# A change to a kernel

A Trainium2 kernel in raw Bass. Each change is traced through the code before it is run; then its result is given, and at the end why.

## The inputs

From the reference program:

~~~python
kernel_name = 'mk_seq_postln_d1_jaxref_r4_48e3b0'
~~~

The reference program's inputs, by name, type and shape:

~~~text
L0_attn_x: float32 [1, 2048, 512]
L0_attn_w_q: float32 [512, 512]
L0_attn_w_k: float32 [512, 512]
L0_attn_w_v: float32 [512, 512]
L0_attn_w_o: float32 [512, 512]
L0_ffn_w_gate: int8 [512, 2048]
L0_ffn_w_up: int8 [512, 2048]
L0_ffn_w_down: int8 [2048, 512]
L0_ffn_s_gate: float32 [2048]
L0_ffn_s_up: float32 [2048]
L0_ffn_s_down: float32 [512]
~~~

## The kernel

This version passes the check below. Parts that the changes do not touch are left out, as marked.

~~~python
from contextlib import ExitStack
import concourse.bass as bass
from concourse import mybir
ALU = mybir.AluOpType
ACT = mybir.ActivationFunctionType
AX_X = mybir.AxisListType.X
F32 = mybir.dt.float32
F32R = mybir.dt.float32r
BF16 = mybir.dt.bfloat16
I8 = mybir.dt.int8
I32 = mybir.dt.int32
P = 128
T = 2048
C = 512
INTER = 2048
HD = 32
KC = C // P
HG = P // HD
G = C // P
BLK = 512
NB = T // BLK
TB = BLK // P
QGRP = 128
SCALE = float(HD) ** -0.5
# ... lines 25 to 27 left out
MROW = 3 * HD
# ... lines 29 to 31 left out
QSTEPS = 3
def quantize_tile(dve, nc, raw, quant, sign, small, step, base, sign_done, nth, signs):
    nc.vector.tensor_reduce(small[:, 0:4], raw.rearrange("p (g c) -> p g c", c=QGRP), AX_X, ALU.add,
                            apply_absolute_value=True).then_inc(step, 1)
    dve.wait_ge(step, base + 1)
    nc.vector.tensor_scalar(small[:, 4:8], small[:, 0:4], 1.0 / QGRP, W_EPS, ALU.mult, ALU.max).then_inc(step, 1)
    dve.wait_ge(step, base + 2)
    dve.wait_ge(sign_done, nth)
    for g in range(C // QGRP):
        cols = slice(g * QGRP, (g + 1) * QGRP)
        last = nc.vector.tensor_scalar(quant[:, cols], quant[:, cols], small[:, 4 + g:5 + g], None, ALU.is_gt)
    last.then_inc(step, 1)
    dve.wait_ge(step, base + 3)
    for g in range(C // QGRP):
        cols = slice(g * QGRP, (g + 1) * QGRP)
        last = nc.vector.scalar_tensor_tensor(quant[:, cols], quant[:, cols], small[:, 4 + g:5 + g], sign[:, cols],
                                              ALU.mult, ALU.mult)
    last.then_inc(signs, 1)
def project_program(nc, x, w_qkv, w_o, rope, parts, v_all, wo_hi, wo_lo, ident, spare):
    NT = 3 * G
    NP = 2 * G + TB
    NR = 2 * G
    with ExitStack() as ctx:
        def sb(name, shape, dt):
            return ctx.enter_context(nc.sbuf_tensor("pj_" + name, shape, dt))
        def sem(name):
            return ctx.enter_context(nc.semaphore("pj_" + name))
        wt_hi = sb("wt_hi", [P, NT, KC, P], F32R)
        wt_lo = sb("wt_lo", [P, NT, KC, P], F32R)
        w_raw = spare[:, 0, :].rearrange("p (j c) -> p j c", c=C)
        w_q = spare[:, 1:3, :].rearrange("p a (j s c) -> p (a j) s c", s=2, c=C)
        w_small = sb("w_small", [P, 4, 8], F32)
        x_nat = sb("x_nat", [P, TB, C], F32)
        xt_hi = sb("xt_hi", [P, KC, BLK], F32R)
        xt_lo = sb("xt_lo", [P, KC, BLK], F32R)
        rope_t = sb("rope_t", [P, 2, BLK], F32)
        proj = sb("proj", [P, 2, BLK], F32)
        turned = sb("turned", [P, 2, BLK], F32)
        by_cos = sb("by_cos", [P, 2, BLK], F32)
        rotated = sb("rotated", [P, 2, BLK], F32)
        split = sb("split", [P, 4, 2, BLK], F32R)
        ps_t = ctx.enter_context(nc.psum_tensor("pj_ps_t", [P, KC, BLK], F32))
        ps_o = ctx.enter_context(nc.psum_tensor("pj_ps_o", [P, 4, BLK], F32))
        ident_zero, ident_ready, passed = sem("ident_zero"), sem("ident_ready"), sem("passed")
        w_loaded, w_sign, wo_sign = [sem(f"w_loaded{j}") for j in range(4)], sem("w_sign"), sem("wo_sign")
        w_step, w_signs, w_sub, w_ste = sem("w_step"), sem("w_signs"), sem("w_sub"), sem("w_ste")
        w_turned, w_hi_done, w_lo_done = sem("w_turned"), sem("w_hi_done"), sem("w_lo_done")
        wo_loaded, wo_step, wo_signs, wo_sub, wo_ste = (
            sem("wo_loaded"), sem("wo_step"), sem("wo_signs"), sem("wo_sub"), sem("wo_ste"))
        wo_turned, wo_hi_done, wo_lo_done = sem("wo_turned"), sem("wo_hi_done"), sem("wo_lo_done")
        x_loaded, rope_loaded = sem("x_loaded"), sem("rope_loaded")
        x_turned, x_hi_done, x_lo_done = sem("x_turned"), sem("x_hi_done"), sem("x_lo_done")
        prod_ready, prod_copied = sem("prod_ready"), sem("prod_copied")
        turn_done, cos_done, sin_done, rope_done = sem("turn_done"), sem("cos_done"), sem("sin_done"), sem("rope_done")
        split_hi, split_lo, stored = sem("split_hi"), sem("split_lo"), [sem(f"stored{i}") for i in range(4)]
# ... lines 87 to 112 stand in the diff
                def load_wo(b):
                    sp.wait_ge(wo_ste, b + O1)
                    sp.dma_start(w_raw[:, 0, :], w_o[b]).then_inc(wo_loaded, 16)
                def load_rope(b):
                    sp.wait_ge(rope_done, b * NR + R2)
                    sp.dma_start(rope_t[:], rope[b]).then_inc(rope_loaded, 16)
                def body(b, last):
                    for i in range(NR):
                        if i == 4 and not last:
                            load_x(b + 1)
                            load_wo(b + 1)
                        sp.wait_ge(split_lo, b * NR + (O4 + i + 1))
# ... lines 125 to 133 stand in the diff
                body(NB - 1, True)
                for s in stored:
                    sp.wait_ge(s, 16 * (NB * NR // 4 + 1))
            @block.gpsimd
            def _(pool):
                def straight_through(j, signs, sub, n, ste):
                    pool.wait_ge(signs, n)
                    nc.gpsimd.tensor_tensor(w_q[:, j, 1, :], w_q[:, j, 0, :], w_raw[:, j, :],
                                            ALU.subtract).then_inc(sub, 1)
                    pool.wait_ge(sub, n)
                    nc.gpsimd.tensor_tensor(w_q[:, j, 0, :], w_raw[:, j, :], w_q[:, j, 1, :],
                                            ALU.add).then_inc(ste, 1)
                pool.sem_inc(w_ste, W4)
                pool.sem_inc(wo_ste, O1)
                pool.sem_inc(split_lo, O4)
                nc.gpsimd.memset(ident[:], 0.0).then_inc(ident_zero, 1)
# ... lines 150 to 189 stand in the diff
                        pe.wait_ge(x_lo_done, b * KC + (k + 1))
                        for t in range(TB):
# ... lines 192 to 303 stand in the diff
def unit_width(b, unit):
    return BLK if unit[3] < b else (unit[2] + 1) * P
AU = [len(units(b)) for b in range(NB)]
KT = [TB * (b + 1) for b in range(NB)]
NA, NK = sum(AU), sum(KT)
CUM_K = [sum(KT[:b]) for b in range(NB + 1)]
RING = 4
S3 = 3
U3 = 3
HOLD = 8.0
MAXIMA = (2, 3, 0, 1)
ORDINAL = {m: n for n, m in enumerate(MAXIMA)}
def block_tiles(b):
    full, diagonal = KT[b] - TB, TB
    return sorted(range(KT[b]), key=lambda i: i if i < full else (i - full + 0.5) * full / diagonal - 0.5 if full else i)
TILES = [(b, i) for b in range(NB) for i in block_tiles(b)]
DIAGONAL = [i >= KT[b] - TB for b, i in TILES]
LAST_USE = {c: max(t for t, (b, i) in enumerate(TILES) if i // TB == c) for c in range(NB)}
FIRST_USE = {c: min(t for t, (b, i) in enumerate(TILES) if i // TB == c) for c in range(NB)}
def first_query(t):
    b, i = TILES[t]
    return max(0, i - (KT[b] - TB)) * P
def masks_until(t):
    return 2 * sum(DIAGONAL[:t + 1])
def pass_order(last):
    SIGNAL, LOAD = 0.2, 5.0
    scores = [("scores", t, j) for t in range(NK) for j in range(HG)]
    maxima = []
    for m in MAXIMA[:2] if last else MAXIMA:
        maxima += [("max", m, u) for u in range(AU[m])] + [("turn", m)]
    products = []
    for t in range(NK):
        products += [("sums", t), ("values", t)]
        if t + 1 in CUM_K:
            products[-1:] = [("fold", TILES[t][0]), ("values", t), ("copy", TILES[t][0])]
    order = []
    pe = act = vector = pool = 0.0
    score_free, unit_free = [0.0] * S3, [0.0] * U3
    at = {("placed", 0): 0.0, ("placed", 1): 0.0, ("loaded", 2, 0): 0.0, ("loaded", 3, 0): LOAD, "turned": 0.0}
    chain, waiting, added, folds = 0.0, None, set(), set()
    later = []
    never = 1e9
    def width(t):
        return 1 - first_query(t) / BLK
    while scores or maxima or products:
        while later and later[0][0] <= max(vector, pe):
            vector = max(vector, later[0][0]) + 0.8
            order.append(later.pop(0)[1])
# ... lines 352 to 370 left out
        if products:
            kind, t = products[0]
            ready = 0.0
            if kind == "sums" or kind == "values" and t in added:
                ready = at.get(("mask", t) if DIAGONAL[t] else ("exp", t, HG - 1), never)
                if t in CUM_K:
                    ready = max(ready, at["turned"])
            elif kind == "fold":
                ready = chain
            starts.append((ready, 2, products))
        chosen = min(((max(pe, r + SIGNAL), rank), n) for n, (r, rank, _) in enumerate(starts))
# ... lines 382 to 385 left out
        kind, t = step[0:2]
        if kind == "turn":
# ... lines 388 to 391 left out
        elif kind == "max":
# ... lines 393 to 402 left out
        elif kind == "scores":
# ... lines 404 to 411 left out
            elif step[2] == HG - 1 and t not in CUM_K and not DIAGONAL[t] and t < CUM_K[b + 1] - 3:
                start = max(act + SIGNAL, chain)
                by_vector, by_pool = max(vector, start) + 2.6, max(pool, start) + 5.1
                name, done = ("vector", by_vector) if soon > act + 3 and by_vector <= by_pool else ("gpsimd", by_pool)
                if b in folds:
                    take = done <= act + HOLD
                else:
                    take = ("sums", waiting) in products and done <= at["exp", waiting, HG - 1] + HOLD
                if take:
                    order.append(("add", t, None if b in folds else waiting, name))
                    added |= {t} if b in folds else {t, waiting}
                    folds.add(b)
                    chain, waiting = done + SIGNAL, None
                    if name == "vector":
                        vector = done
                    else:
                        pool = done
# ... lines 429 to 432 left out
        elif kind == "copy":
            vector = max(vector, pe + SIGNAL) + 0.6
            act = max(act, pe + SIGNAL) + 0.5
            at["turned"] = max(vector, act)
            later += [(vector + 0.7, ("invert", t)), (vector + 1.4, ("scale", t))]
        elif kind == "fold":
            pe += 1.03
            chain = pe + SIGNAL
        else:
            pe += 0.17 + 0.86 * width(t)
            if kind == "values":
# ... lines 444 to 447 left out
def add_numbers(order):
    numbers = {}
    for n, (_, t, before, _) in enumerate([step for step in order if step[0] == "add"], 1):
# ... lines 451 to 454 left out
def attention_program(nc, parts, y_all, v_all, ident):
    with ExitStack() as ctx:
        def sb(name, shape, dt):
            return ctx.enter_context(nc.sbuf_tensor("at_" + name, shape, dt))
        def sem(name):
            return ctx.enter_context(nc.semaphore("at_" + name))
# ... lines 461 to 468 left out
        ones = sb("ones", [P, HD], F32)
# ... lines 470 to 474 left out
        inv_t = sb("inv_t", [P, BLK // HD], F32)
# ... lines 476 to 479 left out
        ps_y = ctx.enter_context(nc.psum_tensor("at_ps_y", [P, BLK], F32))
        ps_l = ctx.enter_context(nc.psum_tensor("at_ps_l", [P, BLK], F32))
# ... lines 482 to 490 left out
        y_copied, sums_turned, inverted, scaled, passed = (
            sem("y_copied"), sem("sums_turned"), sem("inverted"), sem("scaled"), sem("passed"))
# ... lines 493 to 500 left out
        def passes(eng, body):
            with eng.Fori(0, G - 1) as g:
                body(g, False)
            body(G - 1, True)
        orders = {last: pass_order(last) for last in (False, True)}
        numbers = {last: add_numbers(orders[last]) for last in orders}
        NADD = sum(step[0] == "add" for step in orders[False])
        NFOLD = sum(step[0] == "fold" for step in orders[False])
        def add(eng, vector, g, last, step, folds):
            _, t, other, _ = step
            n = numbers[last][t]
            if other is None:
                eng.wait_ge(added, g * NADD + (n - 1))
                first = acc[:]
            else:
                eng.wait_ge(folded, g * NFOLD + (folds + 1))
                first = probs[:, other % RING, :, :]
            eng.wait_ge(exp_done, g * NE + (S3 + HG * (t + 1)))
            vector.tensor_tensor(acc[:], first, probs[:, t % RING, :, :], ALU.add).then_inc(added, 1)
        def before(m):
            return PH + ORDINAL[m]
        with nc.Block() as block:
            @block.gpsimd
            def _(pool):
# ... lines 525 to 535 left out
                nc.gpsimd.tensor_copy(ident16[:], ident[:]).then_inc(consts_ready, 1)
                def body(g, last):
                    folds = 0
                    for step in orders[last]:
                        folds += step[0] == "fold"
                        if step[0] == "add" and step[3] == "gpsimd":
                            add(pool, nc.gpsimd, g, last, step, folds)
                        if step[0] == "scores":
                            _, t, j = step
                            if not DIAGONAL[t] or j % 2 == 0:
                                continue
                            pool.wait_ge(exp_done, g * NE + (S3 + HG * t + j + 1))
                            pool.sem_inc(passed, 1)
                            lo = first_query(t)
                            tri = probs[:, t % RING, j - 1:j + 1, lo:lo + P]
                            nc.gpsimd.affine_select(out=tri, in_=tri, compare_op=ALU.is_ge, fill=0.0, base=0,
                                                    pattern=[[0, 2], [1, P]], channel_multiplier=-1).then_inc(masked, 1)
                passes(pool, body)
            @block.sync
            def _(sp):
                def load(stack, b, w, g, order, done):
                    for r, part in enumerate(order):
                        src = parts[w, g, b].rearrange("(j d) r t -> d j r t", d=HD)[:, :, part, :]
                        sp.dma_start(stack[r * HD:(r + 1) * HD].bitcast(F32), src).then_inc(done, 16)
# ... lines 560 to 563 left out
                def load_v(g, b):
                    sp.dma_start(v_grp[:, b * TB:(b + 1) * TB, :],
                                 v_all[:, b * TB:(b + 1) * TB, bass.ds(g * P, P)]).then_inc(v_loaded[b], 16)
# ... lines 567 to 570 left out
                with sp.Fori(0, G - 1) as g:
                    for b in range(NB - 1):
                        sp.wait_ge(values_done, g * NK + (VR + CUM_K[b + 1]))
                        load_q(g + 1, b)
                    for b in range(NB):
                        sp.wait_ge(values_done, g * NK + (VR + LAST_USE[b] + 1))
# ... lines 577 to 580 left out
            def _(pe):
                pe.sem_inc(values_done, VR)
                pe.sem_inc(folded, C1)
# ... lines 584 to 605 left out
                def turn_maxima(g, m, n, r0=0):
                    wait_bank(g)
                    pe.wait_ge(max_ready, g * NB + n)
                    for qt in range(TB):
                        last = nc.tensor.transpose(ps_m[:, (r0 + len(ring)) % U3, qt * P:(qt + 1) * P],
                                                   turn_in[:, m % 2, qt, :], ident[:])
# ... lines 612 to 618 left out
                def body(g, last):
# ... lines 620 to 622 left out
                    for step in orders[last]:
                        kind = step[0]
                        if kind == "scores":
# ... lines 626 to 634 left out
                        elif kind == "fold":
                            upto = max(numbers[last][t] for t in numbers[last] if TILES[t][0] == step[1])
                            pe.wait_ge(added, g * NADD + upto)
                            for j in range(HG):
                                last_mm = nc.tensor.matmul(ps_l[j * HD:(j + 1) * HD, :], ones[:, :], acc[:, j, :],
                                                           start=False, stop=True)
                            last_mm.then_inc(folded, 1)
                        elif kind in ("sums", "values"):
                            t = step[1]
                            b, i = TILES[t]
                            first, final = t in CUM_K, t + 1 in CUM_K
                            if kind == "sums":
# ... lines 647 to 659 left out
                            for j in range(HG):
                                rows = slice(j * HD, (j + 1) * HD)
                                to, lhs = (ps_l, ones[:, :]) if kind == "sums" else (ps_y, v_grp[:, i, rows])
# ... lines 663 to 674 left out
            def _(act):
                def place_maxima(g, m, n, r):
                    act.wait_ge(max_turned, g * NB + n)
                    nc.scalar.activation(q_stack[MROW:P, m, :, :],
                                         ps_m[MROW:P, r % U3, :].unsqueeze(1).to_broadcast([P - MROW, HG, BLK]),
                                         ACT.Copy).then_inc(max_placed, 1)
                act.sem_inc(y_copied, C1)
                act.sem_inc(exp_done, S3)
                act.wait_ge(const_step, 4)
                nc.scalar.activation(k_stack[MROW:P, 2:4, :], tail[MROW:P, 2:4].unsqueeze(2).to_broadcast([P - MROW, 2, T]),
                                     ACT.Copy).then_inc(ones_rows, 1)
                place_maxima(0, 0, 1, R0 + AU[0])
                place_maxima(0, 1, 2, R0 + AU[0] + 1 + AU[1])
                def body(g, last):
                    r = 0
                    for step in orders[last]:
                        if step[0] == "scores":
# ... lines 692 to 698 left out
                            nc.scalar.activation(probs[:, t % RING, j, lo:BLK], ps_s[:, (HG * t + j) % S3, lo:BLK], ACT.Exp,
                                                 scale=SCALE).then_inc(exp_done, 1)
                        elif step[0] == "copy":
# ... lines 702 to 704 left out
                            nc.scalar.activation(y_raw[:, b % 2, :], ps_y[:], ACT.Copy).then_inc(y_copied, 1)
# ... lines 706 to 712 left out
            def _(dve):
                dve.sem_inc(scaled, 2)
                dve.sem_inc(sums_turned, C1)
# ... lines 716 to 726 left out
                def finish_maxima(g, m, n, drained):
# ... lines 728 to 737 left out
                    nc.vector.tensor_tensor(to[:, :, :, 1], neg_max[:, buf, :].rearrange("p (t j) -> p t j", j=HG), hi,
                                            ALU.subtract).then_inc(max_ready, 1)
# ... lines 740 to 745 left out
                def body(g, last):
                    r, drained, folds = 0, U0, 0
                    for step in orders[last]:
                        kind = step[0]
# ... lines 750 to 771 left out
                        elif kind == "scale":
# ... lines 773 to 775 left out
                            nc.vector.tensor_tensor(y_all[:, g, b * BLK:(b + 1) * BLK], y_raw[:, b % 2, :],
                                                    inv_sum[:], ALU.mult).then_inc(scaled, 1)
                passes(dve, body)
def output_program(nc, x, wo_hi, wo_lo, w_ffn, y_all, x1_all, w_ffn_sb):
    TT = T // P
    with ExitStack() as ctx:
        def sb(name, shape, dt):
            return ctx.enter_context(nc.sbuf_tensor("op_" + name, shape, dt))
        def sem(name):
            return ctx.enter_context(nc.semaphore("op_" + name))
# ... lines 786 to 795 left out
        ps_o = ctx.enter_context(nc.psum_tensor("op_ps_o", [P, 4, C], F32))
        ffn_loaded, ffn_done = [sem("ffn_loaded0"), sem("ffn_loaded1")], sem("ffn_done")
        x_loaded = [sem("xin_loaded0"), sem("xin_loaded1")]
        half_set, passed = sem("half_set"), sem("passed")
# ... lines 800 to 803 left out
        LEAD = 2
# ... lines 805 to 808 left out
        with nc.Block() as block:
            @block.sync
            def _(sp):
                def body(n, last):
                    for j in range(4):
                        sp.wait_ge(res_done, n + (j + B4 - 1))
                        sp.dma_start(x_in[:, j % 2, :], x[n + j]).then_inc(x_loaded[j % 2], 16)
                        if not last:
                            sp.wait_ge(ffn_done, n + (j + 1))
                            sp.dma_start(w_i8[:, j % 2, :], w_ffn[n + j]).then_inc(ffn_loaded[j % 2], 16)
                quads(sp, body)
            @block.gpsimd
            def _(pool):
                nc.gpsimd.memset(half[:], -0.5).then_inc(half_set, 1)
                pool.wait_ge(half_set, 1)
                def low(n, j):
                    pool.wait_ge(y_hi_done, n + 1)
                    pool.sem_inc(passed, 1)
                    nc.gpsimd.tensor_tensor(y_lo[:, j, :, :], y_all[:, :, bass.ds(n * P, P)],
                                            y_hi[:, j, :, :].bitcast(F32), ALU.subtract).then_inc(y_lo_done, 1)
                def body(n, last):
                    for j in range(4):
                        if not (last and j + LEAD >= 4):
                            low(n + (j + LEAD), (j + LEAD) % 4)
                        r = j % 2
                        pool.wait_ge(var_done, n + (j + 1))
                        nc.gpsimd.tensor_tensor(rstd[:, r:r + 1], var_eps[:, r:r + 1], half[:], ALU.pow).then_inc(rstd_done, 1)
# ... lines 836 to 853 left out
            def _(act):
                act.sem_inc(ffn_done, B2)
                def high(n, j):
                    act.wait_ge(out_ready, n + 1)
                    nc.scalar.activation(y_hi[:, j, :, :], y_all[:, :, bass.ds(n * P, P)], ACT.Copy).then_inc(y_hi_done, 1)
                def body(n, last):
                    for j in range(4):
                        if not (last and j + LEAD >= 4):
                            high(n + (j + LEAD), (j + LEAD) % 4)
                        if not last:
                            act.wait_ge(ffn_loaded[j % 2], n * 8 + 16 * (j // 2 + 1))
                            nc.scalar.activation(w_ffn_sb[:, n + j, :], w_i8[:, j % 2, :].bitcast(I8),
                                                 ACT.Copy).then_inc(ffn_done, 1)
# ... lines 867 to 870 left out
            def _(dve):
# ... lines 872 to 877 left out
                def body(n, last):
                    for j in range(4):
                        r = j % 2
                        dve.wait_ge(x_loaded[r], n * 8 + 16 * (j // 2 + 1))
                        dve.wait_ge(out_ready, n + (B4 + j + 1))
                        dve.wait_ge(x1_done, n + (j + 1))
                        nc.vector.tensor_tensor(res[:, r, :], ps_o[:, j, :], x_in[:, r, :], ALU.add).then_inc(res_done, 1)
                        dve.wait_ge(res_done, n + (B4 + j + 1))
                        nc.vector.bn_stats(stats[:, r, :], res[:, r, :]).then_inc(stats_done, 1)
                        dve.wait_ge(stats_done, n * 2 + (2 * j + 1))
                        dve.sem_inc(passed, 1)
                        nc.vector.bn_aggr(mean_var[:, r, :], stats[:, r, :]).then_inc(stats_done, 1)
                        dve.wait_ge(stats_done, n * 2 + (2 * j + 2))
                        nc.vector.tensor_scalar(var_eps[:, r:r + 1], mean_var[:, r, 1:2], LN_EPS, None,
                                                ALU.add).then_inc(var_done, 1)
                        if r == 1:
                            normalise(n + (j - 1), 0)
                            normalise(n + j, 1)
                quads(dve, body)
def ffn_program(nc, scales, s_down, out, x1_all, w_ffn_sb, ident, spare, x1t_hi, x1t_lo):
    with ExitStack() as ctx:
        def sb(name, shape, dt):
            return ctx.enter_context(nc.sbuf_tensor("ff_" + name, shape, dt))
        def sem(name):
            return ctx.enter_context(nc.semaphore("ff_" + name))
# ... lines 903 to 920 left out
        consts_loaded, half_set, passed = sem("consts_loaded"), sem("half_set2"), sem("passed")
# ... lines 922 to 926 left out
        z_scaled, z_done, stats_done, var_done, rstd_done, result_done, stored = (
# ... lines 928 to 933 left out
        def blocks(eng, body):
            body(0, True)
            with eng.Fori(1, NB) as b:
                body(b, False)
        with nc.Block() as block:
# ... lines 939 to 958 left out
            def _(pool):
# ... lines 960 to 965 left out
                def body(b, first):
                    for o in range(NO):
                        pool.wait_ge(fuse_hi_done, b * NO + (o + 1))
                        pool.wait_ge(down_done, b * NO + (o + 1))
                        nc.gpsimd.tensor_tensor(fuse_lo[:, o % 2, :], fuse[:, o % 2, :],
                                                fuse_hi[:, o % 2, :].bitcast(F32), ALU.subtract).then_inc(fuse_lo_done, 1)
                        if o == NORM_AT[2] and not first:
                            invert(b)
# ... lines 974 to 976 left out
            def _(pe):
# ... lines 978 to 987 left out
                def body(b, first):
# ... lines 989 to 1019 left out
            def _(act):
                act.sem_inc(gate_done, B2)
                act.wait_ge(consts_loaded, 32)
                def body(b, first):
                    for k in range(KC):
                        act.wait_ge(x1_turned, b * KC + (k + 1))
                        nc.scalar.activation(x1t_hi[:, k, :], ps_gu[:, k // 2, k % 2, :], ACT.Copy).then_inc(x1_hi_done, 1)
                    for o in range(NO):
                        act.wait_ge(gate_ready, b * NO + (o + 1))
                        act.wait_ge(fuse_done, b * NO + (o + 1))
                        nc.scalar.activation(gate[:, o % 2, :], ps_gu[:, 0, o % 2, :], ACT.Silu,
                                             scale=s_gu[:, 0, o:o + 1]).then_inc(gate_done, 1)
                        act.wait_ge(fuse_done, b * NO + (B2 + o + 1))
                        act.wait_ge(down_done, b * NO + (o + 1))
                        nc.scalar.activation(fuse_hi[:, o % 2, :], fuse[:, o % 2, :], ACT.Copy).then_inc(fuse_hi_done, 1)
                blocks(act, body)
            @block.vector
            def _(dve):
# ... lines 1038 to 1066 left out
                def body(b, first):
# ... lines 1068 to 1093 left out
def build(nc, x, w_qkv, w_o, rope, w_ffn, scales, s_down, out):
    xt = x.rearrange("(t p) c -> t p c", p=P)
    with ExitStack() as ctx:
        def sb(name, shape, dt):
            return ctx.enter_context(nc.sbuf_tensor(name, shape, dt))
        ident = sb("ident", [P, P], F32)
        y_all = sb("y_all", [P, G, T], F32)
        parts = nc.dram_tensor("parts", (2, G, NB, P, 2, BLK), F32, kind="Internal").ap()
        wo_hi = sb("wo_hi", [P, G, KC, P], F32R)
        wo_lo = sb("wo_lo", [P, G, KC, P], F32R)
        with nc.sbuf_tensor("v_all", [P, T // P, C], F32) as v_all:
# ... lines 1105 to 1142 left out
~~~

## The check

Each version is built for the chip and then run in the instruction-level simulator with its race detector on. The run must end, and the outputs must be finite and agree with the reference within bounds. A version can fail by a data race, a semaphore race, a deadlock, NaN or inf, wrong values, a read of memory that it has not written, or a refusal by the build. The simulator fills memory that was never written with NaN and refuses most reads of bytes that still belong to an earlier tile.

## Change 1, to the kernel above

~~~diff
--- before.py
+++ after.py
@@ -87,26 +87,20 @@
         W4, KC4, O4, R2, O1 = 4, KC, 4, 2, 1
         WO_AT = 5
         LEAD = 2
-        def tiles(eng, first, then):
-            def body(i, last):
-                for j in range(4):
-                    if not (last and j + LEAD >= 4):
-                        first(i * 4 + (j + LEAD), (j + LEAD) % 4)
-                    then(i * 4 + j, j)
-            for n in range(LEAD):
-                first(n, n)
-            with eng.Fori(0, NT // 4 - 1) as i:
-                body(i, False)
-            body(NT // 4 - 1, True)
+        LAG = TB
+        def weight_tile(n):
+            return (n + NR) % NT
+        def product(p, first):
+            if first:
+                return ("v", p) if p < TB else ("r", p - TB)
+            return ("r", p) if p < NR else ("v", p - NR)
+        def blocks(eng, first_block, body):
+            first_block()
+            with eng.Fori(1, NB) as b:
+                body(b)
         with nc.Block() as block:
             @block.sync
             def _(sp):
-                with sp.Fori(0, NT // 4) as i:
-                    for j in range(4):
-                        sp.wait_ge(w_ste, i * 4 + (j + 1))
-                        sp.dma_start(w_raw[:, j, :], w_qkv[i * 4 + j]).then_inc(w_loaded[j], 16)
-                for s in stored:
-                    sp.sem_inc(s, 16)
                 def load_x(b):
                     sp.wait_ge(x_turned, b * KC + KC4)
                     sp.dma_start(x_nat[:], x[b]).then_inc(x_loaded, 16)
@@ -125,9 +119,15 @@
                         sp.dma_start(parts[i // G, i % G, b], split[:, i % 4, :, :].bitcast(F32)).then_inc(stored[i % 4], 16)
                     if not last:
                         load_rope(b + 1)
-                load_x(0)
+                for s in stored:
+                    sp.sem_inc(s, 16)
+                for n in range(NT):
+                    sp.wait_ge(w_ste, n + 1)
+                    sp.dma_start(w_raw[:, n % 4, :], w_qkv[weight_tile(n)]).then_inc(w_loaded[n % 4], 16)
+                    if n == LEAD - 1:
+                        load_x(0)
                 load_rope(0)
-                sp.wait_ge(w_ste, NT + W4)
+                sp.wait_ge(w_turned, W4 + NT - 3)
                 load_wo(0)
                 with sp.Fori(0, NB - 1) as b:
                     body(b, False)
@@ -150,40 +150,44 @@
                 pool.wait_ge(ident_zero, 1)
                 nc.gpsimd.affine_select(out=ident[:], in_=ident[:], compare_op=ALU.not_equal, fill=1.0, base=0,
                                         pattern=[[-1, P]], channel_multiplier=1).then_inc(ident_ready, 1)
-                with pool.Fori(0, NT // 4) as i:
-                    for j in range(4):
-                        straight_through(j, w_signs, w_sub, i * 4 + (j + 1), w_ste)
-                with pool.Fori(0, NB) as b:
+                def by_cosine(b, i, p):
+                    pool.wait_ge(prod_copied, b * NP + (O4 + p + 1))
+                    pool.wait_ge(rope_done, b * NR + (i + 1))
+                    nc.gpsimd.tensor_tensor(by_cos[:, i % 2, :], proj[:, i % 2, :], rope_t[:, 0, :],
+                                            ALU.mult).then_inc(cos_done, 1)
+                def low(b, i):
+                    pool.wait_ge(split_hi, b * NR + (i + 1))
+                    nc.gpsimd.tensor_tensor(split[:, i % 4, 1, :], rotated[:, i % 2, :],
+                                            split[:, i % 4, 0, :].bitcast(F32), ALU.subtract).then_inc(split_lo, 1)
+                def first_block():
+                    for n in range(NT + LAG + 4):
+                        if n < NT:
+                            straight_through(n % 4, w_signs, w_sub, n + 1, w_ste)
+                        if n == NT:
+                            straight_through(0, wo_signs, wo_sub, 1, wo_ste)
+                        i = n - LAG - TB - 1
+                        if i == 0:
+                            pool.wait_ge(rope_loaded, 16)
+                        if 0 <= i < NR:
+                            by_cosine(0, i, i + TB)
+                        if 1 <= i <= NR:
+                            low(0, i - 1)
+                def body(b):
                     straight_through(0, wo_signs, wo_sub, b + 1, wo_ste)
                     pool.wait_ge(rope_loaded, b * 16 + 16)
-                    def low(i):
-                        pool.wait_ge(split_hi, b * NR + (i + 1))
-                        nc.gpsimd.tensor_tensor(split[:, i % 4, 1, :], rotated[:, i % 2, :],
-                                                split[:, i % 4, 0, :].bitcast(F32), ALU.subtract).then_inc(split_lo, 1)
                     for i in range(NR):
-                        pool.wait_ge(prod_copied, b * NP + (O4 + i + 1))
-                        pool.wait_ge(rope_done, b * NR + (i + 1))
-                        nc.gpsimd.tensor_tensor(by_cos[:, i % 2, :], proj[:, i % 2, :], rope_t[:, 0, :],
-                                                ALU.mult).then_inc(cos_done, 1)
+                        by_cosine(b, i, i)
                         if i:
-                            low(i - 1)
-                    low(NR - 1)
+                            low(b, i - 1)
+                    low(b, NR - 1)
+                blocks(pool, first_block, body)
             @block.tensor
             def _(pe):
                 pe.sem_inc(w_turned, W4)
                 pe.sem_inc(x_turned, KC4)
                 pe.sem_inc(wo_turned, O1)
                 pe.wait_ge(ident_ready, 1)
-                with pe.Fori(0, NT // 4) as i:
-                    for j in range(4):
-                        pe.wait_ge(w_ste, i * 4 + (W4 + j + 1))
-                        pe.wait_ge(w_lo_done, i * 4 + (j + 1))
-                        for k in range(KC):
-                            last = nc.tensor.transpose(ps_t[:, j, k * P:(k + 1) * P],
-                                                       w_q[:, j, 0, k * P:(k + 1) * P], ident[:])
-                        last.then_inc(w_turned, 1)
-                pe.wait_ge(w_lo_done, NT + W4)
-                with pe.Fori(0, NB) as b:
+                def turn_tokens(b):
                     pe.wait_ge(x_loaded, b * 16 + 16)
                     pe.wait_ge(wo_lo_done, b + O1)
                     for k in range(KC):
@@ -192,112 +196,188 @@
                             last = nc.tensor.transpose(ps_t[:, k, t * P:(t + 1) * P],
                                                        x_nat[:, t, k * P:(k + 1) * P], ident[:])
                         last.then_inc(x_turned, 1)
-                    for i in range(NP):
-                        pe.wait_ge(prod_copied, b * NP + (i + 1))
-                        if i < NR:
-                            terms = [(wt_hi, xt_hi), (wt_hi, xt_lo), (wt_lo, xt_hi)]
-                        else:
-                            terms = [(xt_hi, wt_hi), (xt_lo, wt_hi), (xt_hi, wt_lo)]
-                        for n, (w, m) in enumerate(terms):
-                            for k in range(KC):
-                                if i == 0 and n < 2:
-                                    part_done = (x_hi_done, x_lo_done)[n]
-                                    pe.wait_ge(part_done, b * KC + ((KC4 if n == 1 else 0) + k + 1))
-                                if i < NR:
-                                    lhs, rhs = w[:, i, k, :], m[:, k, :]
-                                else:
-                                    lhs, rhs = w[:, k, (i - NR) * P:(i - NR + 1) * P], m[:, 2 * G:3 * G, k, :]
-                                last = nc.tensor.matmul(ps_o[:, i % 4, :], lhs, rhs,
-                                                        start=(n == 0 and k == 0), stop=(n == 2 and k == KC - 1))
-                        last.then_inc(prod_ready, 1)
-                        if i == WO_AT:
+                def turn_weights(j, done):
+                    for k in range(KC):
+                        last = nc.tensor.transpose(ps_t[:, j, k * P:(k + 1) * P], w_q[:, j, 0, k * P:(k + 1) * P], ident[:])
+                    last.then_inc(done, 1)
+                def multiply(b, p, first=False):
+                    pe.wait_ge(prod_copied, b * NP + (p + 1))
+                    kind, i = product(p, first)
+                    if kind == "r":
+                        terms = [(wt_hi, xt_hi), (wt_hi, xt_lo), (wt_lo, xt_hi)]
+                    else:
+                        terms = [(xt_hi, wt_hi), (xt_lo, wt_hi), (xt_hi, wt_lo)]
+                    for n, (w, m) in enumerate(terms):
+                        for k in range(KC):
+                            if p == 0 and n < 2:
+                                part_done = (x_hi_done, x_lo_done)[n]
+                                pe.wait_ge(part_done, b * KC + ((KC4 if n == 1 else 0) + k + 1))
+                            if kind == "r":
+                                lhs, rhs = w[:, i, k, :], m[:, k, :]
+                            else:
+                                lhs, rhs = w[:, k, i * P:(i + 1) * P], m[:, 2 * G:3 * G, k, :]
+                            last = nc.tensor.matmul(ps_o[:, p % 4, :], lhs, rhs,
+                                                    start=(n == 0 and k == 0), stop=(n == 2 and k == KC - 1))
+                    last.then_inc(prod_ready, 1)
+                def first_block():
+                    turn_tokens(0)
+                    for n in range(NT + LAG):
+                        if n < NT:
+                            pe.wait_ge(w_ste, W4 + n + 1)
+                            pe.wait_ge(w_lo_done, n + 1)
+                            if n < KC:
+                                pe.wait_ge(x_lo_done, KC4 + n + 1)
+                            turn_weights(n % 4, w_turned)
+                        if n == NT + 1:
+                            pe.wait_ge(wo_ste, O1 + 1)
+                            turn_weights(0, wo_turned)
+                        if n >= LAG:
+                            pe.wait_ge(w_lo_done, W4 + max(TB, n - LAG + 1))
+                            multiply(0, n - LAG, True)
+                def body(b):
+                    turn_tokens(b)
+                    for p in range(NP):
+                        multiply(b, p)
+                        if p == WO_AT:
                             pe.wait_ge(wo_ste, b + (O1 + 1))
-                            for k in range(KC):
-                                last = nc.tensor.transpose(ps_t[:, 0, k * P:(k + 1) * P],
-                                                           w_q[:, 0, 0, k * P:(k + 1) * P], ident[:])
-                            last.then_inc(wo_turned, 1)
+                            turn_weights(0, wo_turned)
+                blocks(pe, first_block, body)
             @block.scalar
             def _(act):
                 act.sem_inc(prod_copied, O4)
-                def sign(n, j):
-                    act.wait_ge(w_loaded[j], (n - j) * 4 + 16)
+                def magnitude_and_sign(j, done):
+                    nc.scalar.activation(w_q[:, j, 0, :], w_raw[:, j, :], ACT.Abs, scale=2.0)
+                    nc.scalar.activation(w_q[:, j, 1, :], w_raw[:, j, :], ACT.Sign).then_inc(done, 1)
+                def sign(n):
+                    act.wait_ge(w_loaded[n % 4], 16 * (n // 4 + 1))
                     act.wait_ge(w_turned, n + 1)
-                    nc.scalar.activation(w_q[:, j, 0, :], w_raw[:, j, :], ACT.Abs, scale=2.0)
-                    nc.scalar.activation(w_q[:, j, 1, :], w_raw[:, j, :], ACT.Sign).then_inc(w_sign, 1)
-                def high_weights(n, j):
-                    act.wait_ge(w_turned, n + (W4 + 1))
-                    nc.scalar.activation(wt_hi[:, n, :, :], ps_t[:, j, :].rearrange("p (k c) -> p k c", c=P),
+                    magnitude_and_sign(n % 4, w_sign)
+                def sign_wo(b):
+                    act.wait_ge(wo_loaded, b * 16 + 16)
+                    act.wait_ge(wo_turned, b + O1)
+                    magnitude_and_sign(0, wo_sign)
+                def high_weights(n):
+                    act.wait_ge(w_turned, W4 + n + 1)
+                    nc.scalar.activation(wt_hi[:, weight_tile(n), :, :], ps_t[:, n % 4, :].rearrange("p (k c) -> p k c", c=P),
                                          ACT.Copy).then_inc(w_hi_done, 1)
-                tiles(act, sign, high_weights)
-                with act.Fori(0, NB) as b:
+                def high_wo(b):
+                    act.wait_ge(wo_turned, b + (O1 + 1))
+                    nc.scalar.activation(wo_hi[:, b, :, :], ps_t[:, 0, :].rearrange("p (k c) -> p k c", c=P),
+                                         ACT.Copy).then_inc(wo_hi_done, 1)
+                def high_tokens(b):
                     for k in range(KC):
                         act.wait_ge(x_turned, b * KC + (KC4 + k + 1))
                         nc.scalar.activation(xt_hi[:, k, :], ps_t[:, k, :], ACT.Copy).then_inc(x_hi_done, 1)
-                    act.wait_ge(wo_loaded, b * 16 + 16)
-                    act.wait_ge(wo_turned, b + O1)
-                    nc.scalar.activation(w_q[:, 0, 0, :], w_raw[:, 0, :], ACT.Abs, scale=2.0)
-                    nc.scalar.activation(w_q[:, 0, 1, :], w_raw[:, 0, :], ACT.Sign).then_inc(wo_sign, 1)
-                    def high(i):
-                        act.wait_ge(rope_done, b * NR + (R2 + i + 1))
-                        act.wait_ge(stored[i % 4], b * (16 * NR // 4) + 16 * (i // 4 + 1))
-                        nc.scalar.activation(split[:, i % 4, 0, :], rotated[:, i % 2, :], ACT.Copy).then_inc(split_hi, 1)
-                    for i in range(NP):
-                        act.wait_ge(prod_ready, b * NP + (i + 1))
-                        if i < NR:
-                            act.wait_ge(rope_done, b * NR + (i + 1))
-                            nc.scalar.activation(proj[:, i % 2, :], ps_o[:, i % 4, :],
-                                                 ACT.Copy).then_inc(prod_copied, 1)
-                        else:
-                            nc.scalar.activation(v_all[:, b * TB + (i - NR), :], ps_o[:, i % 4, :],
-                                                 ACT.Copy).then_inc(prod_copied, 1)
-                        if 1 <= i <= NR:
-                            high(i - 1)
-                        if i == WO_AT + 1:
-                            act.wait_ge(wo_turned, b + (O1 + 1))
-                            nc.scalar.activation(wo_hi[:, b, :, :], ps_t[:, 0, :].rearrange("p (k c) -> p k c", c=P),
-                                                 ACT.Copy).then_inc(wo_hi_done, 1)
+                def copy(b, p, first=False):
+                    act.wait_ge(prod_ready, b * NP + (p + 1))
+                    kind, i = product(p, first)
+                    if kind == "r":
+                        act.wait_ge(rope_done, b * NR + (i + 1))
+                        nc.scalar.activation(proj[:, i % 2, :], ps_o[:, p % 4, :], ACT.Copy).then_inc(prod_copied, 1)
+                    else:
+                        nc.scalar.activation(v_all[:, b * TB + i, :], ps_o[:, p % 4, :], ACT.Copy).then_inc(prod_copied, 1)
+                def high(b, i):
+                    act.wait_ge(rope_done, b * NR + (R2 + i + 1))
+                    act.wait_ge(stored[i % 4], b * (16 * NR // 4) + 16 * (i // 4 + 1))
+                    nc.scalar.activation(split[:, i % 4, 0, :], rotated[:, i % 2, :], ACT.Copy).then_inc(split_hi, 1)
+                def first_block():
+                    for n in range(LEAD):
+                        sign(n)
+                    high_tokens(0)
+                    for n in range(NT + LAG + 3):
+                        if n + LEAD < NT:
+                            sign(n + LEAD)
+                        if n == NT - 1:
+                            sign_wo(0)
+                        if n < NT:
+                            high_weights(n)
+                        if n == NT + 2:
+                            high_wo(0)
+                        p = n - LAG - 1
+                        if 0 <= p < NP:
+                            copy(0, p, True)
+                        if TB + 2 <= p:
+                            high(0, p - TB - 2)
+                    high(0, NR - 1)
+                def body(b):
+                    high_tokens(b)
+                    sign_wo(b)
+                    for p in range(NP):
+                        copy(b, p)
+                        if 1 <= p <= NR:
+                            high(b, p - 1)
+                        if p == WO_AT + 1:
+                            high_wo(b)
+                blocks(act, first_block, body)
             @block.vector
             def _(dve):
                 dve.sem_inc(w_lo_done, W4)
                 dve.sem_inc(wo_lo_done, O1)
                 dve.sem_inc(x_lo_done, KC4)
                 dve.sem_inc(rope_done, R2)
-                def quantize(n, j):
-                    dve.wait_ge(w_loaded[j], (n - j) * 4 + 16)
+                swap = [(r + HD // 2) % HD for r in range(HD)]
+                def quantize(n):
+                    j = n % 4
+                    dve.wait_ge(w_loaded[j], 16 * (n // 4 + 1))
                     quantize_tile(dve, nc, w_raw[:, j, :], w_q[:, j, 0, :], w_q[:, j, 1, :], w_small[:, j],
                                   w_step, n * QSTEPS, w_sign, n + 1, w_signs)
-                def low_weights(n, j):
+                def quantize_wo(b):
+                    dve.wait_ge(wo_loaded, b * 16 + 16)
+                    quantize_tile(dve, nc, w_raw[:, 0, :], w_q[:, 0, 0, :], w_q[:, 0, 1, :], w_small[:, 0],
+                                  wo_step, b * QSTEPS, wo_sign, b + 1, wo_signs)
+                def low_weights(n):
                     dve.wait_ge(w_hi_done, n + 1)
-                    nc.vector.tensor_tensor(wt_lo[:, n, :, :], ps_t[:, j, :].rearrange("p (k c) -> p k c", c=P),
-                                            wt_hi[:, n, :, :].bitcast(F32), ALU.subtract).then_inc(w_lo_done, 1)
-                tiles(dve, quantize, low_weights)
-                swap = [(r + HD // 2) % HD for r in range(HD)]
-                with dve.Fori(0, NB) as b:
+                    nc.vector.tensor_tensor(wt_lo[:, weight_tile(n), :, :], ps_t[:, n % 4, :].rearrange("p (k c) -> p k c", c=P),
+                                            wt_hi[:, weight_tile(n), :, :].bitcast(F32), ALU.subtract).then_inc(w_lo_done, 1)
+                def low_wo(b):
+                    dve.wait_ge(wo_hi_done, b + 1)
+                    nc.vector.tensor_tensor(wo_lo[:, b, :, :], ps_t[:, 0, :].rearrange("p (k c) -> p k c", c=P),
+                                            wo_hi[:, b, :, :].bitcast(F32), ALU.subtract).then_inc(wo_lo_done, 1)
+                def low_tokens(b):
                     for k in range(KC):
                         dve.wait_ge(x_hi_done, b * KC + (k + 1))
                         nc.vector.tensor_tensor(xt_lo[:, k, :], ps_t[:, k, :], xt_hi[:, k, :].bitcast(F32),
                                                 ALU.subtract).then_inc(x_lo_done, 1)
-                    dve.wait_ge(wo_loaded, b * 16 + 16)
-                    quantize_tile(dve, nc, w_raw[:, 0, :], w_q[:, 0, 0, :], w_q[:, 0, 1, :], w_small[:, 0],
-                                  wo_step, b * QSTEPS, wo_sign, b + 1, wo_signs)
+                def rotate(b, i, p):
+                    dve.wait_ge(prod_copied, b * NP + (O4 + p + 1))
+                    dve.sem_inc(passed, 1)
+                    nc.vector.stream_shuffle(turned[:, i % 2, :], proj[:, i % 2, :], swap).then_inc(turn_done, 1)
+                    dve.wait_ge(turn_done, b * NR + (i + 1))
+                    nc.vector.tensor_tensor(turned[:, i % 2, :], turned[:, i % 2, :], rope_t[:, 1, :],
+                                            ALU.mult).then_inc(sin_done, 1)
+                    dve.wait_ge(sin_done, b * NR + (i + 1))
+                    dve.wait_ge(cos_done, b * NR + (i + 1))
+                    if i >= 2:
+                        dve.wait_ge(split_lo, b * NR + (O4 + i - 1))
+                    nc.vector.tensor_tensor(rotated[:, i % 2, :], by_cos[:, i % 2, :], turned[:, i % 2, :],
+                                            ALU.add).then_inc(rope_done, 1)
+                def first_block():
+                    for n in range(LEAD):
+                        quantize(n)
+                    low_tokens(0)
+                    for n in range(NT + LAG + 3):
+                        if n + LEAD < NT:
+                            quantize(n + LEAD)
+                        if n == NT:
+                            quantize_wo(0)
+                        if n < NT:
+                            low_weights(n)
+                        i = n - LAG - TB - 1
+                        if i == 0:
+                            dve.wait_ge(rope_loaded, 16)
+                        if 0 <= i < NR:
+                            rotate(0, i, i + TB)
+                        if n == NT + 3:
+                            low_wo(0)
+                def body(b):
+                    low_tokens(b)
+                    quantize_wo(b)
                     dve.wait_ge(rope_loaded, b * 16 + 16)
                     for i in range(NR):
-                        dve.wait_ge(prod_copied, b * NP + (O4 + i + 1))
-                        dve.sem_inc(passed, 1)
-                        nc.vector.stream_shuffle(turned[:, i % 2, :], proj[:, i % 2, :], swap).then_inc(turn_done, 1)
-                        dve.wait_ge(turn_done, b * NR + (i + 1))
-                        nc.vector.tensor_tensor(turned[:, i % 2, :], turned[:, i % 2, :], rope_t[:, 1, :],
-                                                ALU.mult).then_inc(sin_done, 1)
-                        dve.wait_ge(sin_done, b * NR + (i + 1))
-                        dve.wait_ge(cos_done, b * NR + (i + 1))
-                        if i >= 2:
-                            dve.wait_ge(split_lo, b * NR + (O4 + i - 1))
-                        nc.vector.tensor_tensor(rotated[:, i % 2, :], by_cos[:, i % 2, :], turned[:, i % 2, :],
-                                                ALU.add).then_inc(rope_done, 1)
+                        rotate(b, i, i)
                         if i == WO_AT + 2:
-                            dve.wait_ge(wo_hi_done, b + 1)
-                            nc.vector.tensor_tensor(wo_lo[:, b, :, :], ps_t[:, 0, :].rearrange("p (k c) -> p k c", c=P),
-                                                    wo_hi[:, b, :, :].bitcast(F32), ALU.subtract).then_inc(wo_lo_done, 1)
+                            low_wo(b)
+                blocks(dve, first_block, body)
 def units(b):
     return ([(j, 1, qt, c) for c in range(b) for qt in range(TB) for j in range(HG)]
             + [(j, n, qt, b) for qt, n in ((0, 4), (1, 2), (2, 1), (3, 1)) for j in range(0, HG, n)])
~~~

### Trace

1. The hunks in order.
 - Helpers: `tiles` goes. `LAG = TB` (4), `weight_tile`, `product` and `blocks` come in. With KC=4, G=4, TB=4, the sizes are NT=12, NP=12, NR=8, NB=4.
 - Sync: the `w_qkv` loads are unrolled in permuted order, `load_x(0)` moves between them, and `load_wo(0)` waits on `w_turned` instead of `w_ste`. These touch `w_raw`, `x_nat` and `rope_t`.
 - Pool: `first_block` mixes `straight_through`, `by_cosine` and `low`. These touch `w_q`, `by_cos`, `split`, `w_ste`, `cos_done` and `split_lo`.
 - Tensor: tokens are turned first, then weights and products are interleaved, using the four banks each of `ps_t` and `ps_o`.
 - Scalar: signs, high halves, product copies and `high` are interleaved.
 - Vector: quantizing, low halves and `rotate` are interleaved.

2. Permutation. `weight_tile(n) = (n + 8) % 12` gives tiles 8..11 for n=0..3 and tiles 0..7 for n=4..11. `product(p, True)` gives v 0..3 and then r 0..7. Product r i at p=4+i needs the weight turned at n=p. PE waits `w_lo_done >= W4 + max(TB, n - LAG + 1)`. For p=4 (n=8) that is 9, so tiles n=0..4 are finished, and tile n=4 is the one read. For p=0 it is 8, so all four v tiles are finished. The weight reads are covered.

3. `ps_t` reuse. Tokens fill banks 0..3 first. For n<4 PE waits `x_lo_done >= KC4 + n + 1`, so Vector has read bank n, and Vector itself waited for Scalar. For n>=4 `w_lo_done >= n + 1` means tile n-4 is finished. The `w_o` transpose at n=13 reuses bank 0 from tile 8. At n=12 PE already waited `w_lo_done >= 4 + 9 = 13`, which covers tile 8. This closes.

4. `w_raw` and `w_q` slot 0 under `load_wo(0)`. `w_turned >= W4 + NT - 3` is 13, so nine transposes (tiles 0..8) are complete. PE's transpose of tile 8 waited `w_ste >= 13`, after Pool's last read of the raw tile. The load is ordered after every slot 0 user. `sign_wo(0)` waits for that load, so its write of `w_q[:, 0]` is ordered as well.

5. Early schedule. SP loads n=0..3 on the initial `w_ste` of 4, and `load_x(0)` meets the initial `x_turned` of 4. Scalar and Vector do tiles 0 and 1 and then the tokens. At iteration n Scalar's `sign(n + 2)` needs `w_turned >= n + 3`, that is, tile n-2 turned. PE at n=4 multiplies p=0. Scalar at n=5 does `copy(0, 0, True)` after `high_weights(5)`, which needs PE's tile 5, and that follows p=0. This phase moves.

6. Pool at n=9, where `i = n - LAG - TB - 1` is 0. `straight_through(1, ..., 10, w_ste)` runs first and brings `w_ste` to 14. `rope_loaded >= 16` is reachable, because SP passes `w_ste >= 12` before `load_rope(0)`. `by_cosine(0, 0, 4)` needs `prod_copied >= 9`, which Scalar's copy of p=4 gives at its n=9. Scalar there needs tile 9 turned (`w_turned >= 14`), and PE has `w_ste` 14. This closes.

7. Pool at n=10, i=1. `straight_through` of tile 10 brings `w_ste` to 15. `by_cosine(0, 1, 5)` needs `prod_copied >= 10`, which Scalar's copy of p=5 gives at its n=10 after `high_weights(10)`. That needs `w_turned >= 15`, which PE can give from `w_ste` 15. Then `if 1 <= i <= NR: low(0, i - 1)` issues `low(0, 0)`, which waits `split_hi >= 1`. Can Scalar produce that while Pool stands here?

8. Scalar's `high(0, 0)` comes from `if TB + 2 <= p: high(0, p - TB - 2)`, first true at p=6. With `p = n - LAG - 1` that is n=11. Within n=11 the program order is:
 - `sign_wo(0)`, which waits `wo_loaded >= 16`. SP reaches that load once `w_turned` is 13, so it passes.
 - `high_weights(11)`, which waits `w_turned >= W4 + 11 + 1 = 16`.
 - `copy(0, 6, True)`.
 - `high(0, 0)`.

9. `w_turned` reaches 16 only with PE's transpose at n=11, behind `pe.wait_ge(w_ste, W4 + n + 1)`, that is, `w_ste >= 16`. `w_ste` starts at 4 and gets one increment per `straight_through`, so 16 needs tile 11. Pool issues that at its own n=11, after `low(0, 0)` of n=10. Pool stands in `low(0, 0)` with `w_ste` at 15.

10. The cycle is: Pool `low(0, 0)` waits for `split_hi`; Scalar's `high(0, 0)` stands behind `high_weights(11)`; that waits for PE's tile 11; PE waits for `w_ste` 16; that needs Pool to leave `low(0, 0)`. Does any other increment break it? `split_hi` is incremented only in `high` and has no `sem_inc` seed. `w_turned` is seeded with 4 and raised once per weight tile, as counted. `w_ste` is raised only by the seed and by tiles 0..11. The engines run their own streams, and the Trainium skill's overview says they synchronize only through semaphores, so a blocked wait holds the later instructions of its queue. Nothing breaks the cycle.

11. Vector at this point. At n=9 it has finished `quantize(11)`, so `w_signs` reaches 12 and tile 11's straight-through would be ready. `rotate(0, 0, 4)` and `rotate(0, 1, 5)` can complete. Vector then stops at `low_weights(11)`, waiting for `w_hi_done >= 12`. SP goes on past `load_wo(0)` and stops at `split_lo >= 5`. All five queues are held.

12. A second place on Scalar: `range(NT + LAG + 3)` is 19 trips, so n=18 gives p=13 and `high(0, 7)`. The line `high(0, NR - 1)` after the loop then issues index 7 again, a ninth increment of `split_hi` in block 0. From block 1 on, `split_hi >= b * NR + (i + 1)` could be met one write early. This lies beyond the stall and is never reached.

13. Later blocks. `body(b)` keeps the order of the old loops: tokens, `w_o`, then products with `high` one behind. For b=1 `turn_tokens` waits `wo_lo_done >= 2`, and PE's last `w_lo_done` wait of the first block, `w_lo_done >= 16`, covers banks 1..3. No new fault shows there.

14. Weighing. The memory reuse traced before the stall is ordered by waits. The cycle among Pool, Scalar and PE around weight tile 11 depends on no timing: each edge is program order or an exact count. It comes before the duplicated `high(0, 7)` could do any harm. The forecast is a deadlock in the projection program during the first block, with Pool at `split_hi >= 1`, Scalar at `w_turned >= 16` and PE at `w_ste >= 16`.

Verdict before the run: it deadlocks (chance of passing: 3 in 100).

### Result

The version deadlocked.

~~~text
DeadlockException: Deadlock detected!
simulate(): machine quiescent with 10 timeline(s) still parked — deadlock:
  Core 0: PL waits for ACT, ACT waits for PE, PE waits for PL.
  The program has branches, so an instruction said to be still to come may never run.
  Core 0: PL is stuck at I-272 (TensorTensor, kernel.py:160): pj_split_hi (Sem135) is 0 and must be >= 1. ACT I-1048 (Activation, kernel.py:282) would add 1, but comes 4 instructions after I-1042, where ACT is stuck; 16 more instructions would add to it.
  Core 0: ACT is stuck at I-1042 (Activation, kernel.py:261): pj_w_turned (Sem113) is 15 and must be >= 16. PE I-616 (Matmult, kernel.py:201) would add 1, but comes 4 instructions after I-612, where PE is stuck.
  Core 0: PE is stuck at I-612 (EventSemaphore, just before kernel.py:201): pj_w_ste (Sem112) is 15 and must be >= 16. PL I-276 (TensorTensor, kernel.py:144) would add 1, but comes 2 instructions after I-272, where PL is stuck.
  Core 0: DVE is stuck at I-1509 (TensorTensor, kernel.py:330): pj_w_hi_done (Sem114) is 11 and must be >= 12. ACT I-1042 (Activation, kernel.py:261) would add 1, but ACT is stuck at it.
  Core 0: SP is stuck at I-9829 (Fused
~~~

## Trying a fix

Step 10's cycle: PL holds at pj_split_hi 0 (needs 1), ACT at pj_w_turned 15 (needs 16), PE at pj_w_ste 15 (needs 16). `high(0, 0)` must precede `high_weights(11)`; issuing it at p=5 does, and bounding p also removes step 12's duplicate. The message is cut at SP.

~~~diff
--- before.py
+++ after.py
@@ -297,6 +297,6 @@
                         if 0 <= p < NP:
                             copy(0, p, True)
-                        if TB + 2 <= p:
-                            high(0, p - TB - 2)
+                        if TB + 1 <= p < NP:
+                            high(0, p - TB - 1)
                     high(0, NR - 1)
                 def body(b):
~~~

At Scalar's n=10, `high(0, 0)` follows `copy(0, 5, True)` and needs only `rotate(0, 0, 4)`, so Pool leaves `low(0, 0)` and issues tile 11. The loop then gives indices 0 to 6 and the closing line index 7: eight increments. Each later `high(0, i)` needs `rotate` i of the previous Vector trip, whose own waits close. The remaining risk is a race in the unrolled loads or the hand-over to block 1, never reached so far; passing is likely. Chance of passing: 88 in 100.

The patched version passed the check.

The patched version passes, so the stall is gone; it was not run on a chip. The patch cures the fault and adds no wait; it gives up one trip of Scalar's lag. "must precede `high_weights(11)`" is false: a later Pool `low` could also break the cycle. "never reached so far" does not hold for the unrolled `w_qkv` loads: step 11 has `quantize(11)` finished. The bound on p was not tested alone.

## Why change 1 failed

The rule comes from the code and the message: each engine's stream runs in order, so a blocked wait holds back the increments behind it. An increment must therefore not stand behind work that needs a later instruction of the engine waiting for it.

Before the change, every `w_qkv` weight tile was finished before the products began, so no wait of a product could hold back one of these tiles.

A chip would be harmed too (not run): the Trainium skill's page on debugging hangs lists an unsatisfiable set of semaphore waits as a cause of kernel hangs.

The trace in hindsight. The forecast was right. Steps 7 to 10 decided it and hold. The message confirms the three stuck waits, and Vector's as step 11 said; its SP line is cut off, so `split_lo` >= 5 there rests on the code.

The second fault, in step 12, is real by the code, but no run showed it. The patched version keeps `high(0, NR - 1)` and ends the loop's own calls at index 6, so index 7 is issued once.

To carry over. When loops on several engines are interleaved by hand with different lags, take the trip at which each wait is issued, find the trip of the increment it needs, and check that nothing ahead of that increment waits, directly or through another engine, for a later instruction of the waiting engine.
